# A change to a kernel

A Trainium2 kernel in raw Bass. Each change is traced through the code before it is run; then its result is given, and at the end why.

## The inputs

From the reference program:

~~~python
kernel_name = 'mk_adaln_d1_jaxref_r8_70cb84'
~~~

The reference program's inputs, by name, type and shape:

~~~text
L0_attn_hidden_states: float32 [16, 512, 128]
L0_attn_Wq: float32 [128, 128]
L0_attn_Wk: float32 [128, 128]
L0_attn_Wv: float32 [128, 128]
L0_attn_Wb: float32 [128, 8]
L0_attn_conv_q_w: float32 [128, 4]
L0_attn_conv_k_w: float32 [128, 4]
L0_attn_conv_v_w: float32 [128, 4]
L0_attn_fir_short_w: float32 [8, 16, 3]
L0_attn_fir_long_w: float32 [8, 16, 31]
L0_attn_floor_W: float32 [128, 8]
L0_attn_floor_b: float32 [8]
L0_attn_fus_W1: float32 [128, 256]
L0_attn_fus_b1: float32 [256]
L0_attn_fus_W2: float32 [256, 32]
L0_attn_fus_b2: float32 [32]
L0_attn_norm_pf_w: float32 [16]
L0_attn_norm_o_w: float32 [16]
L0_attn_Wo: float32 [128, 128]
L0_ffn_router_w1: float32 [128, 128]
L0_ffn_router_w2: float32 [128, 16]
L0_ffn_w1: float32 [16, 128, 256]
L0_ffn_w2: float32 [16, 128, 256]
L0_ffn_w3: float32 [16, 256, 128]
L0_c: float32 [16, 128]
L0_wmod: float32 [128, 768]
~~~

## The kernel

This version passes the check below. Parts that the changes do not touch are left out, as marked.

~~~python
from contextlib import ExitStack
import concourse.bass as bass
from concourse import mybir
FP = mybir.dt.float32
U32 = mybir.dt.uint32
ALU = mybir.AluOpType
ACT = mybir.ActivationFunctionType
AXX = mybir.AxisListType.X
P = 128
NB, S, D = 16, 512, 128
NH, DH = 8, 16
C = 32
# ... lines 13 to 21 left out
LN_EPS = RMS_EPS = 1e-5
L2_EPS = 1e-6
CMAX = 0.2
SA, CA, GA, SB_, CB, GB = range(6)
# ... lines 26 to 42 left out
    first, last = (3 - low) // 2 * 2, (n - top) // 2 * 2
# ... lines 44 to 50 left out
def after(eng, sem, t, ago, per=1, at=None, alone=False):
# ... lines 52 to 61 left out
    def sb(self, name, shape, dt=FP):
        return self.stack.enter_context(self.nc.sbuf_tensor(name, shape, dt))
# ... lines 64 to 67 left out
def stage_setup(nc, g, a):
    DRAWN = 3 + 3 * NQ + NB // 2 - 1
    with ExitStack() as stack:
# ... lines 71 to 113 left out
        def _(act):
# ... lines 115 to 119 left out
            act.activation(gates_row[:, :, :], ps_row[0:NB, 0:2 * D].rearrange("b (k d) -> b k d", k=2),
                           ACT.Copy).then_inc(act_done, 1)
        @block.gpsimd
        def _(pool):
# ... lines 124 to 129 left out
            pool.memset(g.eps_ln[:, :], LN_EPS).then_inc(g.constants, 1)
# ... lines 131 to 213 left out
def need(eng, sem, n, per=1):
    if n >= 0:
        eng.wait_ge(sem, (n + 1) * per)
def unit(n):
    return n if 0 <= n < NCH else None
def stage_front(nc, g, a):
    with ExitStack() as stack:
# ... lines 221 to 223 left out
        st, mv = k.sb("f_st", [P, 4, 6]), k.sb("f_mv", [P, 4, 2])
        dev, rstd, shift = k.sb("f_dev", [P, 4]), k.sb("f_rstd", [P, 4]), k.sb("f_shift", [P, 4])
# ... lines 226 to 253 left out
        names = """ln_step ln_var ln_root ln_inv ln_ready xh_ready x_ps h_ready halo_ready
# ... lines 255 to 258 left out
                   state_ready r_ps r_ready u_ps u_ready u_copied s_ps o1_ps o_ps o_turned o_copied""".split()
# ... lines 260 to 267 left out
        bank, before, count = {}, {}, []
# ... lines 269 to 285 left out
        def _(sp):
            def load_x(n):
                need(sp, s["xh_ready"], n - 3)
# ... lines 289 to 357 left out
        def _(act):
            def take_valid(out, wide):
                for n in range(G2):
                    last = act.activation(by_seq(out[:, :])[:, :, n * DH:(n + 1) * DH],
                                          by_seq(wide[:, :])[:, :, 48 * n:48 * n + DH], ACT.Copy)
                return last
            for i in range(FIRST, NCH):
                t = unit(i + 4)
                if t is not None:
                    need(act, s["sm_turned"], t)
                    need(act, s["nk_inv"], t - 1)
                    act.activation(root[:, :, :], sm_tok[t % 2][:, :, 12:14], ACT.Sqrt, bias=g.eps_l2[:, :]).then_inc(s["nk_root"], 1)
                n = unit(i + 9)
                if n is not None:
                    need(act, s["ln_var"], n)
                    need(act, s["ln_ready"], n - 1)
                    act.activation(dev[:, :], mv[:, :, 1], ACT.Sqrt, bias=g.eps_ln[:, :]).then_inc(s["ln_root"], 1)
                if t is not None:
                    need(act, s["gamma_ready"], t - 1)
                    act.activation(beta[:, :, :], sm_tok[t % 2][:, :, 10:12], ACT.Tanh, scale=0.5).then_inc(s["beta_ready"], 1)
                    if t >= 2:
                        act.wait_ge(sm_out[t % 2], 16 * (t // 2))
                    act.activation(sm_half[t % 2][:, :, :], sm_tok[t % 2][:, :, 0:16], ACT.Copy).then_inc(s["sm_halved"], 1)
                t = unit(i + 5)
                if t is not None:
# ... lines 383 to 388 left out
                    act.activation(square[0][:, :], k_cm[t % D_K][:, :], ACT.Square).then_inc(s["square_k"], 1)
                if n is not None:
                    need(act, s["ln_ready"], n)
                    need(act, s["x_ps"], n - 1)
                    for m in range(4):
                        last = act.activation(xh[:, m, :], x_in[n % 3][:, m, :], ACT.Identity, bias=shift[:, m:m + 1], scale=rstd[:, m:m + 1])
                    last.then_inc(s["xh_ready"], 1)
# ... lines 396 to 401 left out
                if unit(i) is not None:
                    need(act, s["u_ready"], i)
                    need(act, s["o_ps"], i - 1)
# ... lines 405 to 408 left out
                    for n2 in range(G2):
                        cols = slice(n2 * DH, (n2 + 1) * DH)
                        last = act.activation(by_seq(state[i % 2][:, :])[:, :, cols], by_seq(ps_s[:, :])[:, :, cols], ACT.Copy,
                                              scale=g.pair_mask[:, n2 * DH:n2 * DH + 1])
                    last.then_inc(s["state_ready"], 1)
                if t is not None:
# ... lines 415 to 419 left out
                    act.activation(square[1][:, :], q_cm[t % D_Q][:, :], ACT.Square).then_inc(s["square_q"], 1)
                    for m in range(2):
                        need(act, s[f"f{m}_ps"], t)
                        need(act, s["sm_ps"], t - 1)
                        act.activation(hid[m][:, :], ps_p[bank[f"f{m}", t]][:, :], ACT.Gelu, bias=g.fus_b1[:, m:m + 1]).then_inc(s[f"gelu_{m}"], 1)
# ... lines 425 to 429 left out
                if n is not None:
                    need(act, s["x_ps"], n)
# ... lines 432 to 434 left out
                    for m in range(4):
                        b = 4 * (n % 4) + m
                        last = act.activation(hT[n // 4 % 2][:, b, TAPS - 1:], ps[:, m * P:(m + 1) * P], ACT.Identity,
                                              bias=g.mod[:, SA, b:b + 1], scale=g.mod[:, CA, b:b + 1])
                    last.then_inc(s["h_ready"], 1)
                t = unit(i + 4)
                if t is not None:
                    need(act, s["ga_ps"], t - 1)
                    need(act, s["silu_q"], t)
                    for n2 in range(G2):
                        act.activation(heads_q[:, :, n2, :], by_seq(q_cm[t % D_Q][:, :]), ACT.Copy, scale=g.pair_mask[:, n2 * DH:n2 * DH + 1])
                    need(act, s["kg_ready"], t)
                    for n2 in range(G2):
                        last = act.activation(heads_k[:, :, n2, :], by_seq(kg_cm[t % D_KG][:, :]), ACT.Copy, scale=g.pair_mask[:, n2 * DH:n2 * DH + 1])
                    last.then_inc(s["heads_ready"], 1)
        @block.tensor
        def _(pe):
# ... lines 452 to 472 left out
            for i in range(FIRST, NCH):
# ... lines 474 to 511 left out
                if d is not None:
# ... lines 513 to 518 left out
                    per_pair(double(ps_b), narrow(u_tok), lambda b, q: attn[d % D_A][quad(q), 2 * b:2 * b + 2, :].rearrange("p g c -> p (g c)"), never)\
                        .then_inc(s["o_ps"], 1)
# ... lines 521 to 531 left out
                if n is not None:
                    ps = free_bank(pe, "x", n)
                    need(pe, s["xh_ready"], n)
                    for m in range(4):
                        last = pe.transpose(ps[:, m * P:(m + 1) * P], xh[:, m, :], g.ident[:, :])
                    last.then_inc(s["x_ps"], 1)
        @block.vector
        def _(dve):
# ... lines 540 to 554 left out
            for i in range(FIRST, NCH):
# ... lines 556 to 569 left out
                if n is not None:
                    need(dve, s["ln_root"], n)
                    need(dve, s["xh_ready"], n - 1)
                    dve.reciprocal(rstd[:, :], dev[:, :]).then_inc(s["ln_inv"], 1)
                    need(dve, s["ln_inv"], n)
                    dve.scalar_tensor_tensor(shift[:, :], mv[:, :, 0], -1.0, rstd[:, :], ALU.mult, ALU.mult).then_inc(s["ln_ready"], 1)
                if t3 is not None:
# ... lines 577 to 580 left out
                    need(dve, s["o_ps"], t3 - D_A)
# ... lines 582 to 589 left out
                if t4 is not None:
                    need(dve, s["gamma_ready"], t4)
                    need(dve, s["kg_ready"], t4 - 1)
                    dve.tensor_tensor(by_head(kg_tok), by_head(k_tok[t4 % D_KT]), wide(gamma), ALU.mult).then_inc(s["kg_turned"], 1)
                    need(dve, s["r_ready"], t4 - D_W)
                    dve.tensor_tensor(by_head(w_tok[t4 % D_W]), by_head(v_tok[t4 % 2]), wide(bn), ALU.mult).then_inc(s["w_ready"], 1)
                    need(dve, s["kg_turned"], t4)
                    need(dve, s["r_ps"], t4 - D_KG)
                    need(dve, s["heads_ready"], t4 - D_KG)
                    dve.transpose(kg_cm[t4 % D_KG][:, :], kg_tok[:, :]).then_inc(s["kg_ready"], 1)
                part(4, 9)
                if t is not None:
                    need(dve, s["silu_k"], t)
                    need(dve, s["s_ps"], t - D_KT)
                    dve.transpose(k_tok[t % D_KT][:, :], k_cm[t % D_K][:, :]).then_inc(s["k_turned"], 1)
                    need(dve, s["silu_v"], t)
                    if t >= 2:
                        dve.wait_ge(v_out[t % 2], 16 * (t // 2))
                    need(dve, s["w_ready"], t - 2)
                    dve.transpose(by_seq(v_tok[t % 2][:, :]), v_pad[t % 2][:, :, FIR_S - 1:]).then_inc(s["v_turned"], 1)
                if d is not None:
                    need(dve, s["o_ps"], d)
                    need(dve, s["o_copied"], d - 1)
                    dve.transpose(o_wide[:, :], ps_b[:, :]).then_inc(s["o_turned"], 1)
                if t is not None:
                    need(dve, s["v_halo"], t)
                    need(dve, s["s_turned"], t - 1)
                    y = by_seq(short[:, :])
                    dve.tensor_scalar(y, v_pad[t % 2][:, :, 0:C], g.w_short[:, 0:1], None, ALU.mult).then_inc(s["short_step"], 1)
                    need(dve, s["short_step"], 2 * t)
                    dve.scalar_tensor_tensor(y, v_pad[t % 2][:, :, 1:1 + C], g.w_short[:, 1:2], y, ALU.mult, ALU.add).then_inc(s["short_step"], 1)
                    need(dve, s["short_step"], 2 * t + 1)
                    dve.scalar_tensor_tensor(y, v_pad[t % 2][:, :, 2:2 + C], g.w_short[:, 2:3], y, ALU.mult, ALU.add).then_inc(s["short_done"], 1)
                    need(dve, s["short_done"], t)
                    if t >= 2:
                        dve.wait_ge(s_out[t % 2], 16 * (t // 2))
                    dve.transpose(s_tok[t % 2][:, :], short[:, :]).then_inc(s["s_turned"], 1)
                part(9, 13)
                if n1 is not None:
                    dve.wait_ge(xs_in[n1 % 3], 16 * (n1 // 3 + 1))
                    need(dve, s["ln_ready"], n1 - 1)
                    need(dve, s["ln_root"], n1 - 1)
                    for m in range(4):
                        dve.bn_stats(st[:, m, :], x_in[n1 % 3][:, m, :]).then_inc(s["ln_step"], 1)
                    need(dve, s["ln_step"], 4 * n1 + 3)
                    for m in range(4):
                        last = dve.bn_aggr(mv[:, m, :], st[:, m, :])
                    last.then_inc(s["ln_var"], 1)
                if t is not None:
                    need(dve, s["sm_ps"], t)
                    need(dve, s["beta_ready"], t - 2)
                    need(dve, s["nk_root"], t - 2)
                    need(dve, s["sm_halved"], t - 2)
                    dve.transpose(sm_tok[t % 2][:, :, :].rearrange("p b r -> p (b r)"), ps_p[bank["sm", t]][:, :]).then_inc(s["sm_turned"], 1)
                part(13, 15)
                if i % 2 == 1:
                    for m in (i + 1, i + 2):
                        if unit(m) is not None:
                            need(dve, s["solved"], (m // 2 + 1) * SOLVE - 1)
                            need(dve, s["u_ps"], m - D_T)
                            dve.transpose(TT[m % D_T][:, :].rearrange("p (n i) -> p i n", i=C), L[m // 2 % 2][:, m % 2, :, :]).then_inc(s["TT_ready"], 1)
    nc.clear_and_free_semaphores(own)
    with nc.Block():
        pass
def stage_back(nc, g, a):
    with ExitStack() as stack:
        k = Ctx(nc, stack)
        W = NB * C
        v_all, sm_all = k.sb("b_v_all", [P, NCH, NB, C]), k.sb("b_sm_all", [P, NCH, NB, 16])
        s_in, o_in, x_in = ([k.sb(f"b_{n}_in{u}", [P, W]) for u in range(3)] for n in "sox")
        window, fir = k.sb("b_window", [P, C, 2, C]), k.sb("b_fir", [P, C, 2, C])
        y_all = [k.sb(f"b_y{u}", [P, 4, NB, C]) for u in range(2)]
        gate = [k.sb(f"b_gate{u}", [P, 4 * NI, NG]) for u in range(3)]
        floor = k.sb("b_floor", [P, 4 * NI])
        top, nq = k.sb("b_top", [P, 4 * NI]), k.sb("b_nq", [P, 4 * NI])
        minus_half = k.sb("b_minus_half", [P, 4])
        ga_rows, WoB = k.sb("b_ga_rows", [P, NB, D]), k.sb("b_WoB", [P, NB, D])
        rb = k.sb("b_rb", [NB, RH])
        acc, sq = [k.sb(f"b_acc{u}", [P, W]) for u in range(2)], k.sb("b_sq", [P, W])
        by_v, by_o = k.sb("b_by_v", [P, W]), k.sb("b_by_o", [P, W])
# ... lines 670 to 684 stand in the diff
        sm_q, v_q = [k.sem(f"b_sm_q{u}") for u in range(4)], [k.sem(f"b_v_q{u}") for u in range(4)]
        so_in, xs_in = [k.sem(f"b_so_in{u}") for u in range(3)], [k.sem(f"b_xs_in{u}") for u in range(3)]
        x1_out, xh_out, lg_out = ([k.sem(f"b_{n}_out{u}") for u in range(2)] for n in ("x1", "xh", "lg"))
        quad = lambda q: slice(32 * q, 32 * q + 32)
        heads = lambda x: x[:, :].rearrange("p (n d) -> p n d", d=DH)
        seqs = lambda x: x[:, :].rearrange("p (b c) -> p b c", c=C)
        LAST = NCH + 3
        block = stack.enter_context(nc.Block())
        def gate_of(n, t):
            return gate[t // 4 % 3][:, t % 4 * NI:(t % 4 + 1) * NI, n:n + 1].broadcast_to([P, NI, DH])
        @block.sync
        def _(sp):
            def load_quarter(j):
                sp.dma_start(sm_all[:, 4 * j:4 * j + 4, :, :], a.logits[4 * j:4 * j + 4].rearrange("t p n -> p t n")).then_inc(sm_q[j], 16)
                sp.dma_start(v_all[:, 4 * j:4 * j + 4, :, :], a.v_tok[4 * j:4 * j + 4].rearrange("t p n -> p t n")).then_inc(v_q[j], 16)
            def load_unit(t):
                need(sp, s["prod_step"], 3 * (t - 3) + 2)
                sp.dma_start(s_in[t % 3][:, :], a.s_tok[t]).then_inc(so_in[t % 3], 16)
                sp.dma_start(o_in[t % 3][:, :], a.o_tok[t]).then_inc(so_in[t % 3], 16)
                need(sp, s["x_ps"], t - 3)
                for b in range(4):
                    sp.dma_start(x_in[t % 3][quad(b), :], a.rows(a.x, t, b)).then_inc(xs_in[t % 3], 16)
            for q in range(NQ):
                sp.dma_start(window[quad(q), :, :, :], a.windows[q]).then_inc(w_in, 16)
            load_quarter(0)
            load_unit(0)
            load_quarter(1)
            load_unit(1)
            sp.dma_start(ga_rows[:, :, :], a.gate_rows[0:1].broadcast_to([P, NB, D])).then_inc(ga_in, 16)
            load_unit(2)
            load_quarter(2)
            load_quarter(3)
            for i in range(LAST):
                t = unit(i - 1)
                if unit(i + 3) is not None:
                    load_unit(i + 3)
                if t is not None:
                    need(sp, s["x1_ready"], t)
                    for b in range(4):
                        sp.dma_start(a.rows(a.out, t, b), x1[t % 2][quad(b), :, :]).then_inc(x1_out[t % 2], 16)
                    need(sp, s["xh_ready"], t)
                    for b in range(4):
                        sp.dma_start(a.rows(a.xh2, t, b), xh[t % 2][quad(b), :, :]).then_inc(xh_out[t % 2], 16)
                t = unit(i - 3)
                if t is not None:
                    need(sp, s["lg_ready"], t)
                    sp.dma_start(a.route.rearrange("b e s -> e b s")[:, :, t * C:(t + 1) * C],
                                 lg[t % 2][:, :].rearrange("e (b c) -> e b c", c=C)).then_inc(lg_out[t % 2], 16)
            for n, sems in ((64, x1_out), (64, xh_out), (16, lg_out)):
                for sem in sems:
                    sp.wait_ge(sem, n * NCH // 2)
        @block.gpsimd
        def _(pool):
            done = 0
            def inverse_root(out, src, eps, sem):
                nonlocal done
                done += 1
                pool.tensor_scalar(out, src, eps, None, ALU.add).then_inc(s["eps_added"], 1)
                pool.wait_ge(s["eps_added"], done)
                pool.tensor_tensor(out, out, minus_half[:, :], ALU.pow).then_inc(sem, 1)
            pool.memset(minus_half[:, :], -0.5).then_inc(s["exponent"], 1)
            pool.wait_ge(s["exponent"], 1)
            for i in range(LAST):
                m = unit(i - 1)
# ... lines 749 to 755 stand in the diff
                z, zf = gate[j % 3], floor
                act.wait_ge(sm_q[j], 16)
                need(act, s["gates_ready"], j - 1)
                act.activation(nq[:, :].rearrange("p (n g) -> p n g", g=G2), sm_all[:, 4 * j:4 * j + 4, :, 14:16].rearrange("p t b g -> p (t b) g"),
                               ACT.Sqrt, bias=g.eps_l2[:, :]).then_inc(s["q_root"], 1)
                need(act, s["shifted"], j)
                act.activation(z[:, :, 3], z[:, :, 3], ACT.Tanh, scale=0.5)
                act.activation(zf[:, :], zf[:, :], ACT.Tanh, scale=0.5)
                act.activation(z[:, :, 0:3], z[:, :, 0:3], ACT.Exp).then_inc(s["gates_exp"], 1)
            act.wait_ge(w_in, 64)
            act.activation(fir[:, :, :, :], window[:, :, :, ::-1], ACT.Copy).then_inc(s["fir_ready"], 1)
            gate_functions(0)
            act.wait_ge(s["rb_ps"], 1)
            act.activation(rb[:, :], ps_r1[0:NB, 0:RH], ACT.Copy).then_inc(s["rb_ready"], 1)
            gate_functions(1)
            for i in range(LAST):
                t, m, n, l = unit(i), unit(i - 1), unit(i - 2), unit(i - 3)
                if m is not None:
# ... lines 774 to 789 stand in the diff
                        act.wait_ge(lg_out[l % 2], 16 * (l // 2))
                    act.activation(lg[l % 2][:, :], ps_r2[0:E, :], ACT.Copy).then_inc(s["lg_ready"], 1)
                if t is not None:
                    need(act, s["acc_ready"], t)
                    need(act, s["sums_ready"], t - 1)
                    act.activation(sq[:, :], acc[t % 2][:, :], ACT.Square).then_inc(s["sq_ready"], 1)
                    need(act, s["sums_ready"], t)
                    need(act, s["normed_ready"], t - 1)
                    act.activation(factor[:, :], sums[:, :], ACT.Sqrt, bias=g.eps_rms[:, :]).then_inc(s["factor_root"], 1)
                if m is not None:
                    need(act, s["shift_ready"], m)
                    need(act, s["t_ps"], m - 2)
                    if m >= 2:
                        act.wait_ge(xh_out[m % 2], 64 * (m // 2))
                    for c in range(4):
                        last = act.activation(xh[m % 2][:, c, :], x1[m % 2][:, c, :], ACT.Identity, bias=shift[:, c:c + 1], scale=rstd[:, c:c + 1])
                    last.then_inc(s["xh_ready"], 1)
                if t is not None and t % 4 == 2 and t // 4 + 2 < 4:
                    gate_functions(t // 4 + 2)
                if n is not None:
                    need(act, s["r1_ps"], n)
                    need(act, s["r2_ps"], n - 1)
                    act.activation(rh[:, :], ps_r1[:, :], ACT.Silu).then_inc(s["rh_ready"], 1)
        @block.tensor
        def _(pe):
            v_cols = v_all[:, :, :, :].rearrange("p t b c -> p c (t b)")
            def long_fir(j, f, half):
                if half == 0:
                    need(pe, s["y_ready"], 4 * j + f - 2)
                    if f == 0:
                        pe.wait_ge(v_q[j], 16)
                lo = max(4 * j - 1, 0) * NB
                n = (4 * j + 3) * NB - lo
                for c in range(8 * f + 4 * half, 8 * f + 4 * half + 4):
                    for q in range(NQ):
                        out = ps_y[f % 2][quad(q), (c - 8 * f) * 64:(c - 8 * f + 1) * 64]
                        pe.matmul(out, fir[quad(q), c, 1, :], v_cols[quad(q), c, 4 * j * NB:(4 * j + 4) * NB], start=True, stop=False, skip_group_check=True)
                        last = pe.matmul(out[:, 64 - n:], fir[quad(q), c, 0, :], v_cols[quad(q), c, lo:lo + n], start=False, stop=True, skip_group_check=True)
                if half == 1:
                    last.then_inc(s["y_ps"], 1)
            pe.matmul(ps_r1[0:NB, 0:RH], g.mod[:, SB_, :], g.rw1[:, :], start=True, stop=True).then_inc(s["rb_ps"], 1)
            pe.wait_ge(s["fir_ready"], 1)
            for f in range(4):
                for half in range(2):
                    long_fir(0, f, half)
            for i in range(LAST):
                t, m, n, l = unit(i), unit(i - 1), unit(i - 2), unit(i - 3)
                if n is not None:
                    need(pe, s["xh_ready"], n)
                    need(pe, s["hT_ready"], n - 1)
                    for c in range(4):
                        last = pe.transpose(ps_t[:, c * P:(c + 1) * P], xh[n % 2][:, c, :], g.ident[:, :])
                    last.then_inc(s["t_ps"], 1)
                if m is not None:
                    need(pe, s["nT_ready"], m)
                    if m == 0:
                        pe.wait_ge(s["WoB_ready"], 1)
                    for b in range(NB):
                        last = pe.matmul(ps_o[m % 2][quad(b % 4), b // 4 * D:(b // 4 + 1) * D], nT[m % 2][:, b * C:(b + 1) * C], WoB[:, b, :],
                                         start=False, stop=True, skip_group_check=True)
                    last.then_inc(s["o_ps"], 1)
                if l is not None:
                    need(pe, s["rh_ready"], l)
                    need(pe, s["lg_ready"], l - 1)
                    pe.matmul(ps_r2[0:E, :], g.rw2[:, :], rh[:, :], start=True, stop=True).then_inc(s["r2_ps"], 1)
                fir_step = (t // 4 + 1, t % 4) if t is not None and t // 4 + 1 < 4 else None
                if fir_step:
                    long_fir(*fir_step, 0)
                if n is not None:
                    if n == 0:
                        pe.wait_ge(s["rb_ready"], 1)
                    need(pe, s["rh_ready"], n - 1)
                    pe.matmul(ps_r1[:, :], rb[:, :], g.ident[0:NB, 0:NB].unsqueeze(2).broadcast_to([NB, NB, C]), start=True, stop=False)
                    need(pe, s["hT_ready"], n)
                    pe.matmul(ps_r1[:, :], g.rw1[:, :], hT[n % 2][:, :], start=False, stop=True).then_inc(s["r1_ps"], 1)
                if fir_step:
                    long_fir(*fir_step, 1)
# ... lines 867 to 872 stand in the diff
            done = 0
            def then(*ins):
                nonlocal done
                done += len(ins)
                for x in ins:
                    x.then_inc(s["gate_step"], 1)
                dve.wait_ge(s["gate_step"], done)
            def gates_before(j):
                z, zf, r = gate[j % 3], floor, sm_all[:, 4 * j:4 * j + 4, :, :].rearrange("p t b n -> p (t b) n")
                dve.wait_ge(sm_q[j], 16)
                need(dve, s["gates_ready"], j - 1)
                need(dve, s["prod_step"], 3 * (4 * j - 9) + 2)
                then(dve.tensor_tensor(z[:, :, :].rearrange("p (n g) k -> p n (g k)", g=G2), r[:, :, 0:8],
                                       g.fus_b2[:, :].unsqueeze(1).broadcast_to([P, 4 * NB, 8]), ALU.add),
                     dve.tensor_tensor(zf[:, :].rearrange("p (n g) -> p n g", g=G2), r[:, :, 8:10],
                                       g.floor_b[:, :].unsqueeze(1).broadcast_to([P, 4 * NB, G2]), ALU.add))
                then(dve.tensor_tensor(top[:, :], z[:, :, 0], z[:, :, 1], ALU.max))
                then(dve.tensor_tensor(top[:, :], top[:, :], z[:, :, 2], ALU.max))
                dve.tensor_tensor(z[:, :, 0:3], z[:, :, 0:3], top[:, :].unsqueeze(2).broadcast_to([P, 4 * NI, 3]), ALU.subtract)\
                   .then_inc(s["shifted"], 1)
            def gates_after(j):
                z, zf = gate[j % 3], floor
                need(dve, s["q_root"], j)
                then(dve.reciprocal(nq[:, :], nq[:, :]))
                need(dve, s["gates_exp"], j)
                then(dve.tensor_tensor(top[:, :], z[:, :, 0], z[:, :, 1], ALU.add),
                     dve.tensor_scalar(z[:, :, 3], z[:, :, 3], 0.5, 0.5, ALU.mult, ALU.add),
                     dve.tensor_scalar(zf[:, :], zf[:, :], -0.5 * CMAX, 1.0 - 0.5 * CMAX, ALU.mult, ALU.add))
                then(dve.tensor_tensor(top[:, :], top[:, :], z[:, :, 2], ALU.add),
                     dve.tensor_tensor(z[:, :, 3], z[:, :, 3], zf[:, :], ALU.mult))
                then(dve.reciprocal(top[:, :], top[:, :]),
                     dve.tensor_scalar(zf[:, :], z[:, :, 3], -1.0, 1.0, ALU.mult, ALU.add))
                then(dve.tensor_tensor(top[:, :], top[:, :], zf[:, :], ALU.mult))
                then(dve.tensor_tensor(z[:, :, 0:3], z[:, :, 0:3], top[:, :].unsqueeze(2).broadcast_to([P, 4 * NI, 3]), ALU.mult))
                dve.tensor_tensor(z[:, :, 2], z[:, :, 2], nq[:, :], ALU.mult).then_inc(s["gates_ready"], 1)
            def gate_long(j, f):
                need(dve, s["y_ps"], 4 * j + f)
                need(dve, s["gates_ready"], j)
                need(dve, s["add_step"], 2 * (4 * (j - 2) + 3) + 1)
                dst = y_all[j % 2][:, :, :, :].rearrange("p t b c -> p (t b) c")[:, :, 8 * f:8 * f + 8]
                by = gate[j % 3][:, f // 2:4 * NI:G2, 1:2].broadcast_to([P, 4 * NB, 8])
                dve.tensor_tensor(dst, ps_y[f % 2][:, :].rearrange("p (c n) -> p n c", c=8), by, ALU.mult).then_inc(s["y_ready"], 1)
            gates_before(0)
            dve.wait_ge(ga_in, 16)
            dve.tensor_tensor(WoB[:, :, :], ga_rows[:, :, :], g.Wo[:, :].unsqueeze(1).broadcast_to([P, NB, D]), ALU.mult).then_inc(s["WoB_ready"], 1)
            gates_after(0)
            gates_before(1)
            for f in range(4):
                gate_long(0, f)
            gates_after(1)
            for i in range(LAST):
                t, m, n, l = unit(i), unit(i - 1), unit(i - 2), unit(i - 3)
                if t is not None:
                    dve.wait_ge(so_in[t % 3], 32 * (t // 3 + 1))
                    dve.wait_ge(v_q[t // 4], 16)
                    need(dve, s["gates_ready"], t // 4)
                    need(dve, s["normed_ready"], t - 2)
                    need(dve, s["acc_ready"], t - 1)
                    dve.tensor_tensor(heads(acc[t % 2]), heads(s_in[t % 3]), gate_of(0, t), ALU.mult).then_inc(s["prod_step"], 1)
                    dve.tensor_tensor(heads(by_v), v_all[:, t, :, :].rearrange("p b (g d) -> p (b g) d", d=DH), gate_of(3, t), ALU.mult)\
                       .then_inc(s["prod_step"], 1)
                    dve.tensor_tensor(heads(by_o), heads(o_in[t % 3]), gate_of(2, t), ALU.mult).then_inc(s["prod_step"], 1)
                if n is not None:
                    need(dve, s["t_ps"], n)
                    need(dve, s["r1_ps"], n - 2)
                    dve.tensor_tensor(seqs(hT[n % 2]), seqs(ps_t), g.mod[:, CB, :].unsqueeze(2).broadcast_to([P, NB, C]), ALU.mult).then_inc(s["hT_ready"], 1)
                if t is not None:
                    need(dve, s["prod_step"], 3 * t + 1)
                    dve.tensor_tensor(acc[t % 2][:, :], acc[t % 2][:, :], by_v[:, :], ALU.add).then_inc(s["add_step"], 1)
                    need(dve, s["prod_step"], 3 * t + 2)
# ... lines 943 to 951 stand in the diff
                    if t // 4 + 1 < 4:
# ... lines 953 to 959 stand in the diff
                    need(dve, s["sums_step"], t)
                    dve.tensor_reduce(sums[:, :], heads(sq), AXX, ALU.add).then_inc(s["sums_ready"], 1)
                    if t % 4 == 2 and t // 4 + 2 < 4:
                        gates_before(t // 4 + 2)
                    need(dve, s["factor_root"], t)
                    dve.reciprocal(factor[:, :], factor[:, :]).then_inc(s["factor_ready"], 1)
                    need(dve, s["factor_ready"], t)
                    dve.scalar_tensor_tensor(heads(normed), heads(acc[t % 2]), DH ** 0.5, factor[:, :].unsqueeze(2).broadcast_to([P, NI, DH]),
                                             ALU.mult, ALU.mult).then_inc(s["normed_ready"], 1)
                    need(dve, s["normed_ready"], t)
                    need(dve, s["o_ps"], t - 2)
                    dve.transpose(nT[t % 2][:, :], normed[:, :]).then_inc(s["nT_ready"], 1)
                    if t % 4 == 2 and t // 4 + 2 < 4:
                        gates_after(t // 4 + 2)
def stage_route(nc, g, a):
    with ExitStack() as stack:
        k = Ctx(nc, stack)
        lg = k.sb("route_lg", [P, 2, S])
        work = k.sb("route_work", [P, 2, S])
        junk = k.sb("route_exp", [P, 2, S])
        best = k.sb("best", [P, 2, CAP])
        at = k.sb("at", [P, 2, CAP], U32)
        atf = k.sb("atf", [P, 2, CAP])
        neg = k.sb("neg", [P, 2])
        tot = k.sb("tot", [P, 2])
        rest = k.sb("rest", [P, 2])
        turned = k.sb("turned", [P, 2, CAP])
        loaded, step, neg_ready, exp_ready = k.sem("route_in"), k.sem("route_step"), k.sem("neg_ready"), k.sem("exp_ready")
        block = stack.enter_context(nc.Block())
        @block.sync
        def _(sp):
            for t in range(2):
                sp.dma_start(lg[:, t, :], a.route[8 * t:8 * t + 8].rearrange("b e s -> (b e) s")).then_inc(loaded, 16)
            sp.wait_ge(loaded, 32)
        @block.scalar
        def _(act):
            act.wait_ge(neg_ready, 1)
            for t in range(2):
                act.activation(junk[:, t, :], lg[:, t, :], ACT.Exp, bias=neg[:, t:t + 1], accum_out=tot[:, t:t + 1])
            for t in range(2):
                last = act.activation(best[:, t, :], best[:, t, :], ACT.Exp, bias=neg[:, t:t + 1])
            last.then_inc(exp_ready, 1)
        @block.vector
        def _(dve):
            done = 0
            def then(*ins):
                nonlocal done
                done += len(ins)
                for x in ins:
                    x.then_inc(step, 1)
                dve.wait_ge(step, done)
            dve.wait_ge(loaded, 32)
            for r in range(CAP // 8):
                cols = slice(8 * r, 8 * r + 8)
                src = [(lg if r == 0 else work)[:, t, :] for t in range(2)]
                then(*[dve.max(best[:, t, cols], src[t]) for t in range(2)])
                then(*[dve.max_index(at[:, t, cols], best[:, t, cols], src[t]) for t in range(2)])
                if r < CAP // 8 - 1:
                    then(*[dve.match_replace(work[:, t, :], best[:, t, cols], src[t], -3.0e38) for t in range(2)])
            then(dve.tensor_scalar(neg[:, :], best[:, :, 0], -1.0, None, ALU.mult))
            dve.engine_nop().then_inc(neg_ready, 1)
            then(dve.tensor_copy(atf[:, :, :], at[:, :, :]))
            then(*[dve.tensor_scalar(atf[:, t, :], atf[:, t, :], g.row_base[:, t:t + 1], None, ALU.add) for t in range(2)])
            then(*[dve.transpose(turned[:, t, :], atf[:, t, :]) for t in range(2)])
            then(dve.tensor_copy(g.slot_row[:, :, :].rearrange("p e (t b) -> p t b e", t=2),
                                 turned[:, :, :].rearrange("p t (b e) -> p t b e", b=2)))
            dve.wait_ge(exp_ready, 1)
            then(dve.reciprocal(tot[:, :], tot[:, :]))
            then(*[dve.tensor_scalar(best[:, t, :], best[:, t, :], tot[:, t:t + 1], None, ALU.mult) for t in range(2)])
            then(dve.reduce_sum(rest[:, :], best[:, :, :], AXX))
            then(dve.tensor_scalar(rest[:, :], rest[:, :], 1e-9, None, ALU.add))
            then(dve.reciprocal(rest[:, :], rest[:, :]))
            then(*[dve.tensor_scalar(best[:, t, :], best[:, t, :], rest[:, t:t + 1], None, ALU.mult) for t in range(2)])
            then(*[dve.transpose(turned[:, t, :], best[:, t, :]) for t in range(2)])
            then(dve.tensor_copy(g.slot_w[:, :, :].rearrange("p e (t b) -> p t b e", t=2),
                                 turned[:, :, :].rearrange("p t (b e) -> p t b e", b=2)))
def stage_experts(nc, g, a):
    with ExitStack() as stack:
        k = Ctx(nc, stack)
        N = NB * CAP
# ... lines 1040 to 1234 left out
~~~

## The check

Each version is built for the chip and then run in the instruction-level simulator with its race detector on. The run must end, and the outputs must be finite and agree with the reference within bounds. A version can fail by a data race, a semaphore race, a deadlock, NaN or inf, wrong values, a read of memory that it has not written, or a refusal by the build. The simulator fills memory that was never written with NaN and refuses most reads of bytes that still belong to an earlier tile.

## Change 1, to the kernel above

~~~diff
--- before.py
+++ after.py
@@ -670,15 +670,15 @@
         sums, factor = k.sb("b_sums", [P, NI]), k.sb("b_factor", [P, NI])
         normed, nT = k.sb("b_normed", [P, W]), [k.sb(f"b_nT{u}", [P, W]) for u in range(2)]
         x1, xh = ([k.sb(f"b_{n}{u}", [P, 4, D]) for u in range(2)] for n in ("x1", "xh"))
-        total, off, var = k.sb("b_total", [P, 4]), k.sb("b_off", [P, 4]), k.sb("b_var", [P, 4])
-        rstd, shift, junk = k.sb("b_rstd", [P, 4]), k.sb("b_shift", [P, 4]), k.sb("b_junk", [P, 4, D])
+        st, mv = k.sb("b_st", [P, 4, 6]), k.sb("b_mv", [P, 4, 2])
+        rstd, shift = k.sb("b_rstd", [P, 4]), k.sb("b_shift", [P, 4])
         hT, rh, lg = [k.sb(f"b_hT{u}", [P, W]) for u in range(2)], k.sb("b_rh", [P, W]), [k.sb(f"b_lg{u}", [E, W]) for u in range(2)]
         ps_y = [k.ps(f"b_ps_y{u}") for u in range(2)]
         ps_o = [k.ps(f"b_ps_o{u}") for u in range(2)]
         ps_t, ps_r1, ps_r2 = k.ps("b_ps_t"), k.ps("b_ps_r1"), k.ps("b_ps_r2")
         names = """fir_ready WoB_ready rb_ps rb_ready y_ps y_ready gate_step shifted gates_exp q_root factor_root exponent eps_added gates_ready
                    prod_step add_step acc_ready sq_ready sums_step sums_ready factor_ready normed_ready nT_ready
-                   x_ps o_ps x1_ready off_ready var_ready rstd_ready shift_ready xh_ready
+                   x_ps o_ps x1_ready st_ready var_ready rstd_ready shift_ready xh_ready
                    t_ps hT_ready r1_ps rh_ready r2_ps lg_ready""".split()
         s = {n: k.sem("b_" + n) for n in names}
         w_in, ga_in = k.sem("b_w_in"), k.sem("b_ga_in")
@@ -749,7 +749,7 @@
                 if m is not None:
                     need(pool, s["var_ready"], m)
                     need(pool, s["xh_ready"], m - 1)
-                    inverse_root(rstd[:, :], var[:, :], LN_EPS, s["rstd_ready"])
+                    inverse_root(rstd[:, :], mv[:, :, 1], LN_EPS, s["rstd_ready"])
         @block.scalar
         def _(act):
             def gate_functions(j):
@@ -774,16 +774,7 @@
                     need(act, s["o_ps"], m)
                     if m >= 2:
                         act.wait_ge(x1_out[m % 2], 64 * (m // 2))
-                    need(act, s["off_ready"], m - 1)
-                    for c in range(4):
-                        last = act.activation(x1[m % 2][:, c, :], ps_o[m % 2][:, c * D:(c + 1) * D], ACT.Copy, accum_out=total[:, c:c + 1])
-                    last.then_inc(s["x1_ready"], 1)
-                    need(act, s["off_ready"], m)
-                    need(act, s["rstd_ready"], m - 1)
-                    for c in range(4):
-                        last = act.activation(junk[:, c, :], ps_o[m % 2][:, c * D:(c + 1) * D], ACT.Square, bias=off[:, c:c + 1], scale=D ** -0.5,
-                                              accum_out=var[:, c:c + 1])
-                    last.then_inc(s["var_ready"], 1)
+                    act.activation(x1[m % 2][:, :, :].rearrange("p b d -> p (b d)"), ps_o[m % 2][:, :], ACT.Copy).then_inc(s["x1_ready"], 1)
                 if l is not None:
                     need(act, s["r2_ps"], l)
                     if l >= 2:
@@ -867,6 +858,7 @@
                 if t is not None:
                     pe.wait_ge(xs_in[t % 3], 64 * (t // 3 + 1))
                     need(pe, s["var_ready"], t - 2)
+                    need(pe, s["x1_ready"], t - 2)
                     pe.matmul(ps_o[t % 2][:, :], g.ident[:, :], x_in[t % 3][:, :], start=True, stop=False, skip_group_check=True).then_inc(s["x_ps"], 1)
         @block.vector
         def _(dve):
@@ -943,9 +935,16 @@
                     need(dve, s["y_ready"], 4 * (t // 4) + 3)
                     dve.tensor_tensor(by_o[:, :], by_o[:, :], y_all[t // 4 % 2][:, t % 4, :, :].rearrange("p b c -> p (b c)"), ALU.add).then_inc(s["add_step"], 1)
                 if m is not None:
-                    need(dve, s["x1_ready"], m)
+                    need(dve, s["o_ps"], m)
+                    need(dve, s["var_ready"], m - 1)
+                    for c in range(4):
+                        dve.bn_stats(st[:, c, :], ps_o[m % 2][:, c * D:(c + 1) * D]).then_inc(s["st_ready"], 1)
+                    need(dve, s["st_ready"], 4 * m + 3)
+                    need(dve, s["rstd_ready"], m - 1)
                     need(dve, s["shift_ready"], m - 1)
-                    dve.tensor_scalar(off[:, :], total[:, :], -D ** -1.5, None, ALU.mult).then_inc(s["off_ready"], 1)
+                    for c in range(4):
+                        last = dve.bn_aggr(mv[:, c, :], st[:, c, :])
+                    last.then_inc(s["var_ready"], 1)
                 if t is not None:
                     need(dve, s["add_step"], 2 * t + 1)
                     dve.tensor_tensor(acc[t % 2][:, :], acc[t % 2][:, :], by_o[:, :], ALU.add).then_inc(s["acc_ready"], 1)
@@ -953,7 +952,7 @@
                         gate_long(t // 4 + 1, t % 4)
                 if m is not None:
                     need(dve, s["rstd_ready"], m)
-                    dve.scalar_tensor_tensor(shift[:, :], off[:, :], D ** 0.5, rstd[:, :], ALU.mult, ALU.mult).then_inc(s["shift_ready"], 1)
+                    dve.scalar_tensor_tensor(shift[:, :], mv[:, :, 0], -1.0, rstd[:, :], ALU.mult, ALU.mult).then_inc(s["shift_ready"], 1)
                 if t is not None:
                     need(dve, s["sq_ready"], t)
                     dve.tensor_tensor(heads(sq), heads(sq), g.pf_sq[:, :].unsqueeze(1).broadcast_to([P, NI, DH]), ALU.mult).then_inc(s["sums_step"], 1)
~~~

### Trace

1. The hunks in order.
- Buffers: `total`, `off`, `var` and `junk` go; `st` [P,4,6] and `mv` [P,4,2] arrive. `off_ready` becomes `st_ready`.
- Pool: `inverse_root` reads `mv[:, :, 1]` in place of `var`.
- ScalarE: two groups of four activations become one copy of `ps_o[m % 2]` into `x1[m % 2]`. The waits `off_ready` (m-1), `off_ready` (m) and `rstd_ready` (m-1) go with them.
- PE: `need(pe, s["x1_ready"], t - 2)` is added before the `start=True` matmul into `ps_o[t % 2]`.
- VectorE: the wait on `x1_ready` becomes `o_ps`. Four `bn_stats` on `ps_o[m % 2]` and four `bn_aggr` into `mv` are added, with waits on `var_ready`, `st_ready`, `rstd_ready` and `shift_ready`.
- `shift` is now computed from `mv[:, :, 0]` with factor -1.0.

2. Space and shapes. Per partition, `junk` alone freed 4·128·4 = 2048 bytes; `st` and `mv` take 96 + 32. The space falls. The copy's input is `ps_o[...][:, :]`, 512 fp32 in one bank as the four `c * D` slices show, and its output flattens [P,4,128] to 512. `mv[:, :, 1]` is [P,4] with step 2 in SBUF, which Pool can read. `bn_stats` takes one PSUM input, which is legal for VectorE.

3. Is the arithmetic right? Stage front uses the same pair: `bn_stats` into six values, `bn_aggr` into two, `mv[:, :, 1]` as variance under a square root, and `mv[:, :, 0]` times -1.0 times `rstd` as shift. Here rstd = (var + eps)^-0.5, and xh = rstd·x1 - mean·rstd. The values agree with layer norm.

4. Counts of `st_ready`: four increments per m, and the wait is `4 * m + 3`, thus value 4m+4. For m=0 that is 4, for m=7 it is 32, for m=15 it is 64. Only VectorE increments, and `need(dve, s["var_ready"], m - 1)` stands before the next group. Each count is exact.

5. Reuse of the small tiles.
- `st` at m is rewritten after `var_ready` m-1, which `bn_aggr` m-1 raised last.
- `mv` is read by Pool (closed by `rstd_ready` m-1) and by the shift instruction (closed by `shift_ready` m-1).
- `rstd` is rewritten after `need(pool, s["xh_ready"], m - 1)`, and xh m-1 itself waited for shift m-1, so both readers are done.
- `shift` is rewritten after `rstd_ready` m, which follows `xh_ready` m-1. Nothing is open among these.

6. Reuse of `ps_o`. At t=2, PE overwrites bank 0. It waits for `var_ready` 0, so VectorE has read the bank, and for `x1_ready` 0, so ScalarE has too. The same holds at t=15 for bank 1 with m=13. The added PE wait replaces what `var_ready` from ScalarE used to give.

7. Are ScalarE and VectorE kept apart within `ps_o[m % 2]`? ScalarE waits for `o_ps` m and, for m >= 2, `x1_out`. VectorE waits for `o_ps` m and `var_ready` m-1. At m=0 both become free on the same increment and read the same bank over all 128 partitions. Formerly only ScalarE read the bank. The Trainium skill, on PSUM bank collisions, says that a ScalarE read and a VectorE read of one bank and quadrant at once raise an error and corrupt the reads. No line here orders the two. Whether the simulator's detector counts read against read is not shown, so this point stays as a fault on the chip and a possible one in the check.

8. What did the removed ScalarE waits also close? xh reads `x1[m % 2]`, which ScalarE writes itself. Before, VectorE waited for `x1_ready` m before raising `off_ready` m, and ScalarE waited for `off_ready` m. The later wait on `shift_ready` m carried the same fact. That chain proved the x1 write complete before xh read it.

9. Does a new path prove it? The line before xh is `need(act, s["shift_ready"], m)`. Shift m needs `rstd_ready` m, from Pool, which needs `var_ready` m, from `bn_aggr`, which needs `st_ready`, then `o_ps` m. None of these needs `x1_ready` m.

10. First trip, i=1: m=0, t=1. After the x1 copy ScalarE issues the square for t=1 and waits for `sums_ready` 1. VectorE raises that after `need(dve, s["sq_ready"], t)`. The square is queued behind the copy on ScalarE, a strict FIFO by the skill, so its completion plausibly covers the copy. The middle trip i=8, m=7, t=8 runs the same way through `sums_ready` 8. These trips are plausibly shielded.

11. Last trip of m. `v_all` is quartered by 4 in four loads and S/C = 16, so NCH=16 and LAST=19. At i=16: t=None, m=15, n=14, l=13. ScalarE waits for `o_ps` 15 and `x1_out[1]` at 64·7 = 448, and issues the copy into `x1[1]`. Then for l=13 it waits for `r2_ps` 13 and `lg_out[1]` at 96, and copies `lg`. The `if t is not None` block with its square and `sums_ready` wait is skipped. Then come `shift_ready` 15, `t_ps` 13, `xh_out[1]` at 448, and xh reads `x1[1]`.

12. Does any of those waits imply `x1_ready` 15?
- `x1_out` and `xh_out` at 448 count stores through unit 13.
- `r2_ps` 13 and `t_ps` 13 are PE work. PE's wait on `x1_ready` is only under t, the greatest being t-2 = 13.
- `shift_ready` 15 follows step 9. VectorE at i=16 waits for `t_ps` 14, `r1_ps` 12, `o_ps` 15, and Pool's chain with `xh_ready` 14.
- SP's wait on `x1_ready` 15 leads only to stores of unit 15.
The answer is no. The one instruction between is the `lg` copy, and no wait on its completion stands before xh.

13. Does engine order excuse it? The skill's vector page says that a same-engine read after write is not made safe by the pipeline and that the vendor's compiler wants a semaphore for it; it gives a stale case on ScalarE as well. The measured remedy of an intervening instruction is stated for VectorE. The kernel itself puts a wait between such pairs: `need(dve, s["ln_inv"], n)`, `pool.wait_ge(s["eps_added"], done)`. So the write of `x1[1]` and the read by xh 15 are unordered.

14. Write after read on `x1[m % 2]`: the copy m waits for `o_ps` m, and PE raised that after `need(pe, s["xh_ready"], n)` with n = m-1. Xh m-2 is complete, so this direction closes.

15. Deadlock? VectorE at m needs `o_ps` m, from PE after `nT_ready` m, raised one trip earlier. ScalarE's square needs `acc_ready` t, raised after `bn_aggr` m, which needs nothing from ScalarE's current trip. Pool needs `xh_ready` m-1. PE's new wait at t=2 needs x1 0, issued by ScalarE at i=1. No cycle appears.

16. Weighing. Arithmetic, counts, space and progress hold. Two orders are missing: the two engines' reads of one PSUM bank, met first at m=0 if such pairs are counted, and ScalarE's own read of `x1[1]` at m=15, which no semaphore covers on any schedule. Both are data races, and a detector that follows semaphores is expected to report one of them.

Verdict before the run: it fails with a data race (chance of passing: 14 in 100).

### Result

The version failed with a data race.

~~~text
PsumBankConflict: PSUM bank conflict (core 0): Activation READ(b_ps_o0) and the earlier DVE READ(b_ps_o0) both use PSUM bank 2, partitions 0-31, and nothing orders them: the earlier instruction is DVE instruction #996 and engine Activation is only synchronized with DVE instructions through #989.
Prior Instruction I-14343 : DVE BNStats out=[dt.float32@b_st_set+6:[[24, 128], [1, 6]]] in=[dt.float32@b_ps_o0_set+128:[[512, 128], [1, 128]]]  update:S[b_st_ready]++1
Current Instruction I-12295 : ACT Activation wait:S[b_o_ps]>=1 out=[dt.float32@b_x10_set:[[512, 128], [1, 512]]] in=[dt.float32@b_ps_o0_set:[[512, 128], [1, 512]], 0, 1, 0] func=ActivationFunctionType.Copy  update:S[b_x1_ready]++1
~~~

## Trying a fix

Step 7 found it: the copy waiting for `b_o_ps` >= 1 is m=0, and `BNStats` #996 reads `b_ps_o0`, bank 2, beyond ScalarE's #989. The repair must order these reads; putting VectorE behind `x1_ready` m also supplies the order missed in step 12.

~~~diff
--- before.py
+++ after.py
@@ -936,5 +936,5 @@
                     dve.tensor_tensor(by_o[:, :], by_o[:, :], y_all[t // 4 % 2][:, t % 4, :, :].rearrange("p b c -> p (b c)"), ALU.add).then_inc(s["add_step"], 1)
                 if m is not None:
-                    need(dve, s["o_ps"], m)
+                    need(dve, s["x1_ready"], m)
                     need(dve, s["var_ready"], m - 1)
                     for c in range(4):
~~~

`x1_ready` m comes after the copy's bank read, and that copy waited for `o_ps` m, so `bn_stats` keeps its data order. The copy of m+2 stays behind PE's `var_ready` wait. `shift_ready` m now carries the x1 write to xh, m=15 included. The copy needs nothing from VectorE later than `nT_ready` m, one trip earlier, so no cycle forms. The remaining risk is an unprinted dependency that the removed waits covered. Chance of passing: 91 in 100.

The patched version passed the check.

The pass confirms that `x1_ready` m orders the two bank reads in the check; the patched version was not run on a chip. By the code `shift_ready` m now covers xh's read, which no run tested alone. `bn_stats` gives up its overlap with the copy, and PE's `x1_ready` wait is now implied by `var_ready`. "ScalarE's #989" is a VectorE instruction: "synchronized with DVE instructions through #989".

## Why change 1 failed

The deciding rule is in the Trainium skill's page on PSUM and in the message: two engines may not use one bank and quadrant at once, reads against reads included. In the original kernel only ScalarE read `ps_o`; VectorE waited for `x1_ready` and read `total`. On a chip, such reads that overlap in time raise an error, and the colliding readers mostly get wrong data; this kernel was not run on one.

The trace in hindsight. The forecast before the failing run was right. Step 7 decided it, and the result settles its one doubt, whether the check counts a read against a read: it does.

Recounted: `st_ready` reaches 4, 32 and 64; `x1_out[1]` and `xh_out[1]` at 448 cover the odd units 1 to 13; `lg_out[1]` at l = 13 is 96.

The second fault of steps 8 to 13, `xh` at m = 15 reading `x1[1]` without any wait that implies `x1_ready` 15, was not reported by the failing run. The patched version does not have it: `shift_ready` 15 there follows `bn_stats`, which waits for `x1_ready` 15. Step 10's shielding by `sums_ready` leans on ScalarE finishing in queue order. Step 12 is too narrow about SP: after its wait on `x1_ready` 15 SP also issues the `lg` stores of units 13 to 15. ScalarE waits for the store of unit 13 only at l = 15, after `xh` 15, so the step's answer stands. Step 1 lists `shift_ready` among the waits that came with the added instructions; that VectorE wait is an unchanged line of the diff.

Step 15 says that `bn_aggr` m needs nothing from ScalarE's current trip. In the patched version it needs the copy of m, which ScalarE issues before it waits for `acc_ready` t, so still no cycle forms.

To carry over. When a change lets a second engine use a PSUM bank that another engine already uses, as here where a statistic moved to VectorE while ScalarE still copies the tile out, look for an order between the two engines' accesses to that bank and quadrant, since two reads conflict as well. Also check whether the wait dropped on the first engine was what covered its own later read of the copied tile.
